# A change to a kernel

A Trainium2 kernel in Tile for eight cores. Each change is traced through the code before it is run; then its result is given, and at the end why.

## The reference

~~~python
import numpy as np
import jax
import jax.numpy as jnp
def _softmax(x, axis=-1):
    return jax.nn.softmax(x, axis=axis)
def _gelu(x):
    return jax.nn.gelu(x, approximate=True)
def _silu(x):
    return jax.nn.silu(x)
def _sigmoid(x):
    return jax.nn.sigmoid(x)
def _layernorm(x, axis=-1, eps=1e-5):
    m = jnp.mean(x, axis=axis, keepdims=True)
    v = jnp.var(x, axis=axis, keepdims=True)
    return (x - m) / jnp.sqrt(v + eps)
def _scatter_add(tgt, idx, src, axis=0):
    return tgt.at[idx].add(src)
def _segment_sum(src, seg, n):
    return jax.ops.segment_sum(src, seg, n)
kernel_name = 'mk_adj_preln_d2_adj_128_8f1b4a'
def setup_float32(seed: int = 0):
    np.random.seed(seed)
    _w = jnp.asarray
    def _rec_inputs():
        import jax
        import jax.numpy as jnp
        _gk = jax.random.key(0)
        x = 7.22e-05 + 1 * jax.random.normal(jax.random.fold_in(_gk, 1), (16, 1024, 128), jnp.float32)
        _a = jax.random.bernoulli(jax.random.fold_in(_gk, 2), 0.015625, (1024, 1024))
        _a = jnp.logical_or(_a, jnp.eye(1024, dtype=bool))
        _af = _a.astype(jnp.float32)
        _af = _af * jax.random.uniform(jax.random.fold_in(_gk, 3), (1024, 1024), jnp.float32, 0.05, 1)
        adj = _af
        return x, adj
    x, adj = _rec_inputs()
    def _L0_gnn_setup():
        import jax, jax.numpy as jnp
        import numpy as np
        B, N, C_IN, C_OUT = (8, 8192, 128, 128)
        key = jax.random.key(0)
        k1, k2, k3, k4 = jax.random.split(key, 4)
        stdv = 1.0 / np.sqrt(C_OUT)
        X = jax.random.normal(k1, (B, N, C_IN), dtype=jnp.float32)
        adj = jax.random.uniform(k2, (N, N), dtype=jnp.float32)
        weight = jax.random.uniform(k3, (C_IN, C_OUT), minval=-stdv, maxval=stdv, dtype=jnp.float32)
        bias = jax.random.uniform(k4, (C_OUT,), minval=-stdv, maxval=stdv, dtype=jnp.float32)
        return {'X': X, 'adj': adj, 'weight': weight, 'bias': bias}
    _L0_gnn_all = _L0_gnn_setup()
    _L0_gnn_in = {k: v for k, v in _L0_gnn_all.items() if k in ('weight', 'bias', )}
    del _L0_gnn_all
    def _L1_gnn_setup():
        import jax, jax.numpy as jnp
        import numpy as np
        B, N, D = (32, 1024, 128)
        TIME_STEP = 5
        key = jax.random.key(0)
        ks = jax.random.split(key, 12)
        s2 = 1.0 / np.sqrt(2 * D)
        s1 = 1.0 / np.sqrt(D)
        return {'input': jax.random.normal(ks[0], (B, N, D), jnp.float32), 'in_matrix': jax.random.uniform(ks[1], (N, N), jnp.float32), 'out_matrix': jax.random.uniform(ks[2], (N, N), jnp.float32), 'w3_w': jax.random.normal(ks[3], (D, 2 * D), jnp.float32) * s2, 'w3_b': jnp.zeros((D,), jnp.float32), 'u3_w': jax.random.normal(ks[4], (D, D), jnp.float32) * s1, 'u3_b': jnp.zeros((D,), jnp.float32), 'w4_w': jax.random.normal(ks[5], (D, 2 * D), jnp.float32) * s2, 'w4_b': jnp.zeros((D,), jnp.float32), 'w5_w': jax.random.normal(ks[6], (D, 2 * D), jnp.float32) * s2, 'w5_b': jnp.zeros((D,), jnp.float32), 'u5_w': jax.random.normal(ks[7], (D, D), jnp.float32) * s1, 'u5_b': jnp.zeros((D,), jnp.float32), 'time_step': TIME_STEP}
    _L1_gnn_all = _L1_gnn_setup()
    _L1_gnn_in = {k: v for k, v in _L1_gnn_all.items() if k in ('w3_w', 'w3_b', 'u3_w', 'u3_b', 'w4_w', 'w4_b', 'w5_w', 'w5_b', 'u5_w', 'u5_b', )}
    del _L1_gnn_all
    return {
        "x": x,
        "adj": adj,
        "L0_gnn_weight": _L0_gnn_in["weight"],
        "L0_gnn_bias": _L0_gnn_in["bias"],
        "L1_gnn_w3_w": _L1_gnn_in["w3_w"],
        "L1_gnn_w3_b": _L1_gnn_in["w3_b"],
        "L1_gnn_u3_w": _L1_gnn_in["u3_w"],
        "L1_gnn_u3_b": _L1_gnn_in["u3_b"],
        "L1_gnn_w4_w": _L1_gnn_in["w4_w"],
        "L1_gnn_w4_b": _L1_gnn_in["w4_b"],
        "L1_gnn_w5_w": _L1_gnn_in["w5_w"],
        "L1_gnn_w5_b": _L1_gnn_in["w5_b"],
        "L1_gnn_u5_w": _L1_gnn_in["u5_w"],
        "L1_gnn_u5_b": _L1_gnn_in["u5_b"],
    }
def reference_float32(x, adj, L0_gnn_weight, L0_gnn_bias, L1_gnn_w3_w, L1_gnn_w3_b, L1_gnn_u3_w, L1_gnn_u3_b, L1_gnn_w4_w, L1_gnn_w4_b, L1_gnn_w5_w, L1_gnn_w5_b, L1_gnn_u5_w, L1_gnn_u5_b):
    import jax
    import jax.numpy as jnp
    def _L0_gnn_ref(X, adj, weight, bias):
        import jax, jax.numpy as jnp
        import numpy as np
        B, N, C_IN, C_OUT = (8, 8192, 128, 128)
        support = jnp.einsum('bnc,co->bno', X, weight)
        out = jnp.einsum('nm,bmo->bno', adj, support)
        return out + bias
    def _L1_gnn_ref(input, in_matrix, out_matrix, w3_w, w3_b, u3_w, u3_b, w4_w, w4_b, w5_w, w5_b, u5_w, u5_b, time_step):
        import jax, jax.numpy as jnp
        import numpy as np
        B, N, D = (32, 1024, 128)
        TIME_STEP = 5
        def step(h, _):
            m_in = jnp.einsum('nm,bmd->bnd', in_matrix, h)
            m_out = jnp.einsum('nm,bmd->bnd', out_matrix, h)
            av = jnp.concatenate([m_in, m_out], axis=-1)
            u3 = h @ u3_w.T + u3_b
            z = jax.nn.sigmoid(av @ w3_w.T + w3_b + u3)
            r = jax.nn.sigmoid(av @ w4_w.T + w4_b + u3)
            hv = jnp.tanh(av @ w5_w.T + w5_b + (r * h @ u5_w.T + u5_b))
            h = (1.0 - z) * h + z * hv
            return (h, None)
        h, _ = jax.lax.scan(step, input, None, length=time_step)
        return h
    h = jnp.maximum(_layernorm(x, axis=-1), 0.0)
    x = x + _L0_gnn_ref(h, adj, L0_gnn_weight, L0_gnn_bias)
    h = jnp.maximum(_layernorm(x, axis=-1), 0.0)
    x = x + _L1_gnn_ref(h, adj, adj, L1_gnn_w3_w, L1_gnn_w3_b, L1_gnn_u3_w, L1_gnn_u3_b, L1_gnn_w4_w, L1_gnn_w4_b, L1_gnn_w5_w, L1_gnn_w5_b, L1_gnn_u5_w, L1_gnn_u5_b, 5)
    return x
_drawn_inputs = setup_float32
def setup_float32(seed=0):
    import zlib
    import numpy as np
    out = dict(_drawn_inputs(seed))
    spreads = {'L1_gnn_w3_b': (0.0, 0.1),
     'L1_gnn_u3_b': (0.0, 0.1),
     'L1_gnn_w4_b': (0.0, 0.8),
     'L1_gnn_w5_b': (0.0, 0.1),
     'L1_gnn_u5_b': (0.0, 0.1)}
    factors = {}
    for name, (base, spread) in spreads.items():
        noise = np.random.default_rng([zlib.crc32(name.encode()), seed]).standard_normal(out[name].shape)
        drawn = base * np.exp(spread * noise) if base else spread * noise
        out[name] = jnp.asarray(drawn.astype(out[name].dtype))
    for name, factor in factors.items():
        out[name] = (out[name] * factor).astype(out[name].dtype)
    return out
def setup_inputs():
    return {k: jnp.asarray(v).astype(jnp.bfloat16) for k, v in setup_float32(0).items()}
def reference(**inputs):
    out = reference_float32(**{k: v.astype(jnp.float32) for k, v in inputs.items()})
    return jax.tree.map(lambda v: v.astype(jnp.bfloat16), out)
~~~

## The kernel

This version passes the check below.

~~~python
from contextlib import ExitStack
from concourse import bass, mybir
from concourse.libnrt import ArmIdentity
from concourse.masks import make_identity
from concourse.kernels.custom_comms.operand import get_peer_info
BF = mybir.dt.bfloat16
F16 = mybir.dt.float16
F32 = mybir.dt.float32
ACT = mybir.ActivationFunctionType
ALU = mybir.AluOpType
EPS = 1e-5
N, D, NB, NT, NH = 1024, 128, 2, 8, 2
HN = N // NH
STEPS = 5
CORES = 8
ARMS = 128
def input_shard_spec():
    return {"x": (("core_a", "core_b", "hbm"), None, None)}
def kernel(tc, ins, outs):
    nc = tc.nc
    x, adj, out = ins["x"][:, :, :], ins["adj"][:, :], outs[0][:, :, :]
    with ExitStack() as es:
        cst = es.enter_context(tc.tile_pool(name="cst", bufs=1))
        wk = es.enter_context(tc.tile_pool(name="wk", bufs=3))
        ps = es.enter_context(tc.tile_pool(name="ps", bufs=2, space=bass.MemoryType.PSUM))
        ident = cst.tile([128, 128], BF, name="ident")
        make_identity(nc, ident[:])
        identh = cst.tile([128, 128], F16, name="identh")
        nc.gpsimd.tensor_copy(identh[:], ident[:])
        nhalf = cst.tile([128, NT], F32, name="nhalf")
        nc.gpsimd.memset(nhalf[:], -0.5)
        xs = [cst.tile([128, NT, D], BF, name=f"xs{b}") for b in range(NB)]
        adjn = [cst.tile([128, N], BF, name=f"adjn{t}") for t in range(NT)]
        adj_v = adj.rearrange("(p t) m -> p t m", t=NT)
        def load_x(eng, b):
            eng.dma_start(out=xs[b][:], in_=x[b].rearrange("(p t) d -> p t d", t=NT))
        load_x(nc.sync, 0)
        nc.scalar.dma_start(out=adjn[0][:], in_=adj_v[:, 0, :])
        nc.sync.dma_start(out=adjn[1][:], in_=adj_v[:, 1, :])
        load_x(nc.scalar, 1)
        for t in range(2, NT):
            (nc.sync if t % 2 == 0 else nc.scalar).dma_start(out=adjn[t][:], in_=adj_v[:, t, :])
        w0 = cst.tile([128, D], BF, name="w0")
        w3 = cst.tile([128, 2 * D], BF, name="w3")
        w4 = cst.tile([128, 2 * D], BF, name="w4")
        w5 = cst.tile([128, 2 * D], BF, name="w5")
        u3 = cst.tile([128, D], BF, name="u3")
        u5 = cst.tile([128, D], BF, name="u5")
        b0 = cst.tile([128, D], BF, name="b0")
        bias = cst.tile([128, 5], BF, name="bias")
        nc.sync.dma_start(out=b0[:], in_=ins["L0_gnn_bias"][:].rearrange("(a d) -> a d", a=1).broadcast_to([128, D]))
        for t, n in ((w0, "L0_gnn_weight"), (w4, "L1_gnn_w4_w"), (w3, "L1_gnn_w3_w"), (w5, "L1_gnn_w5_w"),
                     (u3, "L1_gnn_u3_w"), (u5, "L1_gnn_u5_w")):
            nc.sync.dma_start(out=t[:], in_=ins[n][:, :])
        for i, n in enumerate(("w3_b", "w4_b", "w5_b", "u3_b", "u5_b")):
            nc.sync.dma_start(out=bias[:, i:i + 1], in_=ins["L1_gnn_" + n][:].rearrange("(d a) -> d a", a=1))
        def ln_stats(src, n):
            st = wk.tile([128, n, 6], F32, name=f"st{n}")
            mv = wk.tile([128, n, 2], F32, name=f"mv{n}")
            ve = wk.tile([128, n], F32, name=f"ve{n}")
            rs = wk.tile([128, n], F32, name=f"rs{n}")
            nm = wk.tile([128, n], F32, name=f"nm{n}")
            for t in range(n):
                nc.vector.bn_stats(out=st[:, t, :], in_=src[:, t, :])
                nc.vector.bn_aggr(out=mv[:, t, :], in_=st[:, t, :])
            nc.vector.tensor_scalar_add(ve[:], mv[:, :, 1], EPS)
            nc.gpsimd.tensor_tensor(out=rs[:], in0=ve[:], in1=nhalf[:, :n], op=ALU.pow)
            nc.vector.scalar_tensor_tensor(out=nm[:], in0=mv[:, :, 0], scalar=-1.0, in1=rs[:], op0=ALU.mult, op1=ALU.mult)
            return rs, nm
        def norm_act(dst, src, rs, nm, t):
            nc.scalar.activation(out=dst, in_=src, func=ACT.Relu, bias=nm[:, t:t + 1], scale=rs[:, t:t + 1])
        def norm_ts(eng, dst, src, rs, nm, t):
            eng.tensor_scalar(dst, src, rs[:, t:t + 1], nm[:, t:t + 1], op0=ALU.mult, op1=ALU.add)
        h0 = [cst.tile([128, NT, D], BF, name=f"h0{b}") for b in range(NB)]
        for b in range(NB):
            rs, nm = ln_stats(xs[b], NT)
            eng = nc.vector if b == 0 else nc.gpsimd
            for t in range(4):
                norm_act(h0[b][:, t], xs[b][:, t], rs, nm, t)
            for t in range(4, NT):
                norm_ts(eng, h0[b][:, t], xs[b][:, t], rs, nm, t)
            eng.tensor_scalar_max(h0[b][:, 4:NT], h0[b][:, 4:NT], 0.0)
        adjT = [cst.tile([128, NT, 512], BF, name=f"adjT{hf}") for hf in range(NH)]
        for tn in range(NT):
            v = adjn[tn][:].rearrange("p (q t) -> p t q", t=NT)
            p = ps.tile([128, NT, 128], BF, name="T")
            for j in range(NT):
                nc.tensor.transpose(p[:, j], v[:, j], ident[:])
            d = adjT[tn // 4][:, :, (tn % 4) * 128:(tn % 4 + 1) * 128]
            if tn % 4 == 3:
                nc.scalar.copy(d, p[:])
            else:
                nc.vector.tensor_copy(d, p[:])
        xb = [cst.tile([128, NT, D], F32, name=f"xb{b}") for b in range(NB)]
        for b in range(NB):
            for t in range(NT):
                nc.gpsimd.tensor_add(xb[b][:, t], xs[b][:, t], b0[:])
        wT = {}
        w3s = cst.tile([128, D], F32, name="w3s")
        w4s = cst.tile([128, D], F32, name="w4s")
        wb = cst.tile([128, 5, D], F16, name="wb")
        nc.gpsimd.tensor_add(w3s[:], w3[:, 0:D], w3[:, D:2 * D])
        nc.gpsimd.tensor_add(w4s[:], w4[:, 0:D], w4[:, D:2 * D])
        nc.gpsimd.tensor_copy(wb[:, 0], w4s[:])
        nc.gpsimd.tensor_sub(wb[:, 1], w3s[:], w4s[:])
        nc.gpsimd.tensor_add(wb[:, 2], w5[:, 0:D], w5[:, D:2 * D])
        for i, (n, s, dt, idn) in enumerate((("w4", wb[:, 0], F16, identh), ("wd", wb[:, 1], F16, identh),
                                             ("w5", wb[:, 2], F16, identh), ("u3", u3[:], BF, ident), ("u5", u5[:], BF, ident))):
            p = ps.tile([128, 128], dt, name="T")
            nc.tensor.transpose(p[:], s, idn[:])
            wT[n] = cst.tile([128, 128], dt, name="wT" + n)
            nc.scalar.copy(wT[n][:], p[:])
        bz = cst.tile([128, 3], F32, name="bz")
        nc.gpsimd.tensor_add(bz[:, 0:1], bias[:, 0:1], bias[:, 3:4])
        nc.gpsimd.tensor_add(bz[:, 1:2], bias[:, 1:2], bias[:, 3:4])
        nc.gpsimd.tensor_add(bz[:, 2:3], bias[:, 2:3], bias[:, 4:5])
        def prop(hn, hf):
            m = ps.tile([128, HN], F32, name="M")
            for t in range(NT):
                nc.tensor.matmul(m[:], lhsT=hn[t // 4][:, t % 4, :], rhs=adjT[hf][:, t, :], start=(t == 0), stop=(t == NT - 1))
            mT = wk.tile([128, HN], BF, name="mT")
            nc.vector.tensor_copy(mT[:], m[:])
            return mT
        x1 = [[cst.tile([128, 4, D], F32, name=f"x1_{b}{hf}") for hf in range(NH)] for b in range(NB)]
        hN = [[[cst.tile([128, 4, D], F16, name=f"hN{i}{b}{hf}") for hf in range(NH)] for b in range(NB)] for i in range(2)]
        hT = [[cst.tile([128, HN], F16, name=f"hT{b}{hf}") for hf in range(NH)] for b in range(NB)]
        for b in range(NB):
            for hf in range(NH):
                mT = prop([h0[b][:, 0:4], h0[b][:, 4:8]], hf)
                p = ps.tile([128, 4, 128], F32, name="G")
                for j in range(4):
                    nc.tensor.matmul(p[:, j], lhsT=mT[:, j * 128:(j + 1) * 128], rhs=w0[:], start=True, stop=True)
                nc.vector.tensor_add(x1[b][hf][:], p[:], xb[b][:, hf * 4:hf * 4 + 4])
                rs, nm = ln_stats(x1[b][hf], 4)
                for t in range(4):
                    norm_act(hN[0][b][hf][:, t], x1[b][hf][:, t], rs, nm, t)
                p = ps.tile([128, 4, 128], F16, name="T")
                for j in range(4):
                    nc.tensor.transpose(p[:, j], hN[0][b][hf][:, j], identh[:])
                nc.vector.tensor_copy(hT[b][hf][:], p[:].rearrange("p a b -> p (a b)"))
        res = [[cst.tile([128, HN], BF, name=f"res{b}{hf}") for hf in range(NH)] for b in range(NB)]
        for s in range(STEPS):
            for b in range(NB):
                for hf in range(NH):
                    mT = prop([t[:] for t in hN[s % 2][b]], hf)
                    h = hT[b][hf][:]
                    G = ps.tile([128, HN], F32, name="G")
                    nc.tensor.matmul(G[:], lhsT=wT["u3"][:], rhs=h, start=True, stop=False)
                    nc.tensor.matmul(G[:], lhsT=wT["w4"][:], rhs=mT[:], start=False, stop=True)
                    r = wk.tile([128, HN], F16, name="r")
                    nc.scalar.activation(out=r[:], in_=G[:], func=ACT.Sigmoid, bias=bz[:, 1:2])
                    rh = wk.tile([128, HN], F16, name="rh")
                    nc.vector.tensor_mul(rh[:], r[:], h)
                    nc.tensor.matmul(G[:], lhsT=wT["wd"][:], rhs=mT[:], start=False, stop=True, skip_group_check=True)
                    z = wk.tile([128, HN], F16, name="z")
                    nc.scalar.activation(out=z[:], in_=G[:], func=ACT.Sigmoid, bias=bz[:, 0:1])
                    C = ps.tile([128, HN], F32, name="C")
                    nc.tensor.matmul(C[:], lhsT=wT["w5"][:], rhs=mT[:], start=True, stop=False)
                    nc.tensor.matmul(C[:], lhsT=wT["u5"][:], rhs=rh[:], start=False, stop=True)
                    hv = wk.tile([128, HN], F16, name="hv")
                    nc.scalar.activation(out=hv[:], in_=C[:], func=ACT.Tanh, bias=bz[:, 2:3])
                    df = wk.tile([128, HN], F16, name="df")
                    nc.vector.tensor_sub(df[:], hv[:], h)
                    nc.vector.tensor_mul(df[:], df[:], z[:])
                    nc.vector.tensor_add(h, df[:], h)
                    p = ps.tile([128, 4, 128], F16, name="T")
                    for j in range(4):
                        nc.tensor.transpose(p[:, j], hT[b][hf][:, j * 128:(j + 1) * 128], identh[:])
                    if s < STEPS - 1:
                        nc.vector.tensor_copy(hN[(s + 1) % 2][b][hf][:], p[:])
                    else:
                        nc.vector.tensor_add(res[b][hf][:].rearrange("p (t d) -> p t d", d=D), p[:], x1[b][hf][:])
        pa_of = {}
        for k in range(ARMS):
            a = ArmIdentity(k, n=ARMS)
            pa_of[a.logical] = a.pa
        every = [[cst.tile([128, CORES, HN], BF, name=f"every{b}{hf}") for hf in range(NH)] for b in range(NB)]
        out_v = out.rearrange("(r b) (p h f) d -> b h p r (f d)", b=NB, h=NH, f=4)
        with tc.collective(replica_groups=[list(range(CORES))], sems=4,
                           shared_outs=[every[b][hf][:] for b in range(NB) for hf in range(NH)]) as cc:
            for b in range(NB):
                for hf in range(NH):
                    sem = cc.sems[b * NH + hf]
                    for arm in tc.SwitchCoreId([mybir.EngineType.Pool, mybir.EngineType.SP], n=ARMS):
                        rank = arm.logical % CORES
                        root = pa_of[arm.logical - rank]
                        if rank:
                            peer = get_peer_info(arm.pa, root)
                            cc.remote_dma(every[b][hf][:, rank, :], res[b][hf][:], remote_sem=sem, pid=peer.peer_pid,
                                          routing_id=peer.peer_routing_id, dma_engine_mask=peer.peer_dma_mask)
                        else:
                            total = 0
                            cc.wait_entry_barrier(synchronizes=[])
                            for k in range(1, CORES):
                                total += bin(get_peer_info(pa_of[arm.logical + k], root).peer_dma_mask).count("1")
                            cc.wait_inc(sem, total, acquire=[every[b][hf][:]])
                            nc.sync.dma_start(out=out_v[b, hf, :, 0, :], in_=res[b][hf][:])
                            nc.sync.dma_start(out=out_v[b, hf, :, 1:, :], in_=every[b][hf][:, 1:, :])
~~~

## The check

Each version is built for the chip and then run in the instruction-level simulator with its race detector on. The run must end, and the outputs must be finite and agree with the reference within bounds. A version can fail by a data race, a semaphore race, a deadlock, NaN or inf, wrong values, a read of memory that it has not written, or a refusal by the build. The simulator fills memory that was never written with NaN and refuses most reads of bytes that still belong to an earlier tile. Tile gives a tile its slot at its first write; tiles of one tag take their slots in the order in which the code first writes them, while other ready work may be reordered; a deadlock over slots is found when the kernel is built.

## Change 1, to the kernel above

~~~diff
--- before.py
+++ after.py
@@ -8,6 +8,7 @@
 F32 = mybir.dt.float32
 ACT = mybir.ActivationFunctionType
 ALU = mybir.AluOpType
+ENG = mybir.EngineType
 EPS = 1e-5
 N, D, NB, NT, NH = 1024, 128, 2, 8, 2
 HN = N // NH
@@ -19,27 +20,16 @@
 def kernel(tc, ins, outs):
     nc = tc.nc
     x, adj, out = ins["x"][:, :, :], ins["adj"][:, :], outs[0][:, :, :]
+    pe, dve, act, pool, sp = nc.tensor, nc.vector, nc.scalar, nc.gpsimd, nc.sync
     with ExitStack() as es:
         cst = es.enter_context(tc.tile_pool(name="cst", bufs=1))
         wk = es.enter_context(tc.tile_pool(name="wk", bufs=3))
-        ps = es.enter_context(tc.tile_pool(name="ps", bufs=2, space=bass.MemoryType.PSUM))
-        ident = cst.tile([128, 128], BF, name="ident")
-        make_identity(nc, ident[:])
-        identh = cst.tile([128, 128], F16, name="identh")
-        nc.gpsimd.tensor_copy(identh[:], ident[:])
-        nhalf = cst.tile([128, NT], F32, name="nhalf")
-        nc.gpsimd.memset(nhalf[:], -0.5)
+        ps = es.enter_context(tc.tile_pool(name="ps", bufs=1, space=bass.MemoryType.PSUM))
+        es.enter_context(tc.manual_schedule(engines={ENG.PE, ENG.DVE, ENG.Activation, ENG.Pool, ENG.SP}))
         xs = [cst.tile([128, NT, D], BF, name=f"xs{b}") for b in range(NB)]
         adjn = [cst.tile([128, N], BF, name=f"adjn{t}") for t in range(NT)]
         adj_v = adj.rearrange("(p t) m -> p t m", t=NT)
-        def load_x(eng, b):
-            eng.dma_start(out=xs[b][:], in_=x[b].rearrange("(p t) d -> p t d", t=NT))
-        load_x(nc.sync, 0)
-        nc.scalar.dma_start(out=adjn[0][:], in_=adj_v[:, 0, :])
-        nc.sync.dma_start(out=adjn[1][:], in_=adj_v[:, 1, :])
-        load_x(nc.scalar, 1)
-        for t in range(2, NT):
-            (nc.sync if t % 2 == 0 else nc.scalar).dma_start(out=adjn[t][:], in_=adj_v[:, t, :])
+        x_v = x.rearrange("b (p t) d -> b p t d", t=NT)
         w0 = cst.tile([128, D], BF, name="w0")
         w3 = cst.tile([128, 2 * D], BF, name="w3")
         w4 = cst.tile([128, 2 * D], BF, name="w4")
@@ -48,151 +38,417 @@
         u5 = cst.tile([128, D], BF, name="u5")
         b0 = cst.tile([128, D], BF, name="b0")
         bias = cst.tile([128, 5], BF, name="bias")
-        nc.sync.dma_start(out=b0[:], in_=ins["L0_gnn_bias"][:].rearrange("(a d) -> a d", a=1).broadcast_to([128, D]))
+        sp.dma_start(out=xs[0][:, 0:4], in_=x_v[0, :, 0:4])
+        sp.dma_start(out=xs[0][:, 4:8], in_=x_v[0, :, 4:8])
+        for t in range(4):
+            sp.dma_start(out=adjn[t][:], in_=adj_v[:, t, :])
+        sp.dma_start(out=xs[1][:], in_=x_v[1])
+        for t in range(4, NT):
+            sp.dma_start(out=adjn[t][:], in_=adj_v[:, t, :])
+        sp.dma_start(out=b0[:], in_=ins["L0_gnn_bias"][:].rearrange("(a d) -> a d", a=1).broadcast_to([128, D]))
         for t, n in ((w0, "L0_gnn_weight"), (w4, "L1_gnn_w4_w"), (w3, "L1_gnn_w3_w"), (w5, "L1_gnn_w5_w"),
                      (u3, "L1_gnn_u3_w"), (u5, "L1_gnn_u5_w")):
-            nc.sync.dma_start(out=t[:], in_=ins[n][:, :])
+            sp.dma_start(out=t[:], in_=ins[n][:, :])
         for i, n in enumerate(("w3_b", "w4_b", "w5_b", "u3_b", "u5_b")):
-            nc.sync.dma_start(out=bias[:, i:i + 1], in_=ins["L1_gnn_" + n][:].rearrange("(d a) -> d a", a=1))
-        def ln_stats(src, n):
-            st = wk.tile([128, n, 6], F32, name=f"st{n}")
-            mv = wk.tile([128, n, 2], F32, name=f"mv{n}")
-            ve = wk.tile([128, n], F32, name=f"ve{n}")
-            rs = wk.tile([128, n], F32, name=f"rs{n}")
-            nm = wk.tile([128, n], F32, name=f"nm{n}")
-            for t in range(n):
-                nc.vector.bn_stats(out=st[:, t, :], in_=src[:, t, :])
-                nc.vector.bn_aggr(out=mv[:, t, :], in_=st[:, t, :])
-            nc.vector.tensor_scalar_add(ve[:], mv[:, :, 1], EPS)
-            nc.gpsimd.tensor_tensor(out=rs[:], in0=ve[:], in1=nhalf[:, :n], op=ALU.pow)
-            nc.vector.scalar_tensor_tensor(out=nm[:], in0=mv[:, :, 0], scalar=-1.0, in1=rs[:], op0=ALU.mult, op1=ALU.mult)
-            return rs, nm
-        def norm_act(dst, src, rs, nm, t):
-            nc.scalar.activation(out=dst, in_=src, func=ACT.Relu, bias=nm[:, t:t + 1], scale=rs[:, t:t + 1])
-        def norm_ts(eng, dst, src, rs, nm, t):
-            eng.tensor_scalar(dst, src, rs[:, t:t + 1], nm[:, t:t + 1], op0=ALU.mult, op1=ALU.add)
-        h0 = [cst.tile([128, NT, D], BF, name=f"h0{b}") for b in range(NB)]
-        for b in range(NB):
-            rs, nm = ln_stats(xs[b], NT)
-            eng = nc.vector if b == 0 else nc.gpsimd
-            for t in range(4):
-                norm_act(h0[b][:, t], xs[b][:, t], rs, nm, t)
-            for t in range(4, NT):
-                norm_ts(eng, h0[b][:, t], xs[b][:, t], rs, nm, t)
-            eng.tensor_scalar_max(h0[b][:, 4:NT], h0[b][:, 4:NT], 0.0)
-        adjT = [cst.tile([128, NT, 512], BF, name=f"adjT{hf}") for hf in range(NH)]
-        for tn in range(NT):
+            sp.dma_start(out=bias[:, i:i + 1], in_=ins["L1_gnn_" + n][:].rearrange("(d a) -> d a", a=1))
+        eps = cst.tile([128, 1], F32, name="eps")
+        warm = cst.tile([128, 1], F32, name="warm")
+        dve.memset(eps[:], EPS)
+        act.activation(out=warm[:], in_=eps[:], func=ACT.Sqrt)
+        ident = cst.tile([128, 128], BF, name="ident")
+        make_identity(nc, ident[:])
+        identh = cst.tile([128, 128], F16, name="identh")
+        pool.tensor_copy(identh[:], ident[:])
+        class LN:
+            def __init__(self, src, dst, n):
+                self.src, self.dst, self.n = src, dst, n
+                self.st = wk.tile([128, n, 6], F32, name=f"st{n}")
+                self.mv = wk.tile([128, n, 2], F32, name=f"mv{n}")
+                self.sd = wk.tile([128, n], F32, name=f"sd{n}")
+                self.rs = wk.tile([128, n], F32, name=f"rs{n}")
+                self.nm = wk.tile([128, n], F32, name=f"nm{n}")
+            def stats(self, ts):
+                for t in ts:
+                    dve.bn_stats(out=self.st[:, t, :], in_=self.src[:, t, :])
+                for t in ts:
+                    dve.bn_aggr(out=self.mv[:, t, :], in_=self.st[:, t, :])
+            def sqrt(self):
+                act.activation(out=self.sd[:], in_=self.mv[:, :, 1], func=ACT.Sqrt, bias=eps[:])
+            def coef(self):
+                dve.reciprocal(self.rs[:], self.sd[:])
+                dve.scalar_tensor_tensor(out=self.nm[:], in0=self.mv[:, :, 0], scalar=-1.0, in1=self.rs[:],
+                                         op0=ALU.mult, op1=ALU.mult)
+            def norm_act(self, ts):
+                for t in ts:
+                    act.activation(out=self.dst[:, t], in_=self.src[:, t], func=ACT.Relu,
+                                   bias=self.nm[:, t:t + 1], scale=self.rs[:, t:t + 1])
+            def norm_ts(self, eng, ts):
+                for t in ts:
+                    eng.tensor_scalar(self.dst[:, t], self.src[:, t], self.rs[:, t:t + 1], self.nm[:, t:t + 1],
+                                      op0=ALU.mult, op1=ALU.add)
+            def relu(self, a, b):
+                dve.tensor_scalar_max(self.dst[:, a:b], self.dst[:, a:b], 0.0)
+        adjT = [cst.tile([128, NT, HN], BF, name=f"adjT{hf}") for hf in range(NH)]
+        tp = {}
+        def adj_t(tn):
             v = adjn[tn][:].rearrange("p (q t) -> p t q", t=NT)
-            p = ps.tile([128, NT, 128], BF, name="T")
+            tp[tn] = ps.tile([128, NT, 128], BF, name=f"tp{tn}", tag=("T0", "T1", "C0", "C1")[tn % 4])
             for j in range(NT):
-                nc.tensor.transpose(p[:, j], v[:, j], ident[:])
+                pe.transpose(tp[tn][:, j], v[:, j], ident[:])
+        def adj_c(tn, eng):
             d = adjT[tn // 4][:, :, (tn % 4) * 128:(tn % 4 + 1) * 128]
-            if tn % 4 == 3:
-                nc.scalar.copy(d, p[:])
+            if eng is act:
+                act.copy(d, tp[tn][:])
             else:
-                nc.vector.tensor_copy(d, p[:])
+                dve.tensor_copy(d, tp[tn][:])
+        M, G, C, T = {}, {}, {}, {}
+        mTs = {}
+        def prop(hn, b, c, ks, tag, lo=0, w=HN):
+            if (b, c) not in M:
+                M[b, c] = ps.tile([128, w], F32, name=f"M{b}{c}", tag=tag)
+            for k in ks:
+                pe.matmul(M[b, c][:], lhsT=hn(k), rhs=adjT[lo // HN][:, k, lo % HN:lo % HN + w], start=(k == 0), stop=(k == NT - 1))
+        def m_copy(eng, b, c, w=HN):
+            mTs[b, c] = wk.tile([128, w], BF, name=f"mT{w}")
+            if eng is act:
+                act.copy(mTs[b, c][:], M.pop((b, c))[:])
+            else:
+                dve.tensor_copy(mTs[b, c][:], M.pop((b, c))[:])
+        h0 = [cst.tile([128, NT, D], F16, name=f"h0{b}") for b in range(NB)]
         xb = [cst.tile([128, NT, D], F32, name=f"xb{b}") for b in range(NB)]
-        for b in range(NB):
-            for t in range(NT):
-                nc.gpsimd.tensor_add(xb[b][:, t], xs[b][:, t], b0[:])
+        ln = [LN(xs[b], h0[b], NT) for b in range(NB)]
+        h0k = [lambda k, b=b: h0[b][:, k] for b in range(NB)]
+        ln[0].stats(range(0, 4))
+        ln[0].stats(range(4, 8))
+        adj_t(0)
+        adj_c(0, act)
+        ln[0].sqrt()
+        adj_t(1)
+        adj_c(1, dve)
+        ln[0].coef()
+        ln[0].norm_act(range(0, 4))
+        ln[0].norm_ts(pool, (6, 7))
+        ln[0].norm_ts(dve, (4, 5))
+        adj_t(2)
+        adj_c(2, dve)
+        adj_t(3)
+        ln[0].relu(4, 8)
+        adj_c(3, dve)
+        prop(h0k[0], 0, 0, range(0, 4), "M0")
+        ln[1].stats(range(0, 4))
+        adj_t(4)
+        adj_c(4, act)
+        ln[1].stats(range(4, 8))
+        prop(h0k[0], 0, 0, range(4, 8), "M0")
+        adj_t(5)
+        ln[1].sqrt()
+        adj_c(5, dve)
+        ln[1].coef()
+        m_copy(act, 0, 0)
+        adj_t(6)
+        adj_c(6, dve)
+        ln[1].norm_ts(pool, range(4, 8))
+        adj_t(7)
+        adj_c(7, dve)
+        ln[1].norm_act(range(0, 4))
+        ln[1].relu(4, 8)
+        x1 = [[cst.tile([128, 4, D], F32, name=f"x1_{b}{hf}") for hf in range(NH)] for b in range(NB)]
+        hN = [[cst.tile([128, 4, D], F16, name=f"hN{b}{hf}") for hf in range(NH)] for b in range(NB)]
+        hT = [[cst.tile([128, HN], F16, name=f"hT{b}{hf}") for hf in range(NH)] for b in range(NB)]
+        Wp = {}
+        def w0_mm(b, hf):
+            Wp[b, hf] = ps.tile([128, 4, D], F32, name=f"Wp{b}{hf}", tag=f"G{hf}")
+            mT = mTs.pop((b, hf))
+            for j in range(4):
+                pe.matmul(Wp[b, hf][:, j], lhsT=mT[:, j * 128:(j + 1) * 128], rhs=w0[:], start=True, stop=True)
+        ln2 = {}
+        def x1_add(b, hf):
+            dve.tensor_add(x1[b][hf][:], Wp[b, hf][:], xb[b][:, hf * 4:hf * 4 + 4])
+            l = ln2[b, hf] = LN(x1[b][hf], hN[b][hf], 4)
+            l.stats(range(4))
+            l.sqrt()
+            l.coef()
+            l.norm_act(range(4))
+        def to_hT_pe(b, hf):
+            T[b, hf] = ps.tile([128, 4, 128], F16, name=f"Ta{b}{hf}", tag=f"T{hf}")
+            for j in range(4):
+                pe.transpose(T[b, hf][:, j], hN[b][hf][:, j], identh[:])
+        def to_hT_copy(b, hf):
+            dve.tensor_copy(hT[b][hf][:], T.pop((b, hf))[:].rearrange("p a b -> p (a b)"))
         wT = {}
+        wb = cst.tile([128, 3, D], F16, name="wb")
         w3s = cst.tile([128, D], F32, name="w3s")
         w4s = cst.tile([128, D], F32, name="w4s")
-        wb = cst.tile([128, 5, D], F16, name="wb")
-        nc.gpsimd.tensor_add(w3s[:], w3[:, 0:D], w3[:, D:2 * D])
-        nc.gpsimd.tensor_add(w4s[:], w4[:, 0:D], w4[:, D:2 * D])
-        nc.gpsimd.tensor_copy(wb[:, 0], w4s[:])
-        nc.gpsimd.tensor_sub(wb[:, 1], w3s[:], w4s[:])
-        nc.gpsimd.tensor_add(wb[:, 2], w5[:, 0:D], w5[:, D:2 * D])
-        for i, (n, s, dt, idn) in enumerate((("w4", wb[:, 0], F16, identh), ("wd", wb[:, 1], F16, identh),
-                                             ("w5", wb[:, 2], F16, identh), ("u3", u3[:], BF, ident), ("u5", u5[:], BF, ident))):
-            p = ps.tile([128, 128], dt, name="T")
-            nc.tensor.transpose(p[:], s, idn[:])
-            wT[n] = cst.tile([128, 128], dt, name="wT" + n)
-            nc.scalar.copy(wT[n][:], p[:])
         bz = cst.tile([128, 3], F32, name="bz")
-        nc.gpsimd.tensor_add(bz[:, 0:1], bias[:, 0:1], bias[:, 3:4])
-        nc.gpsimd.tensor_add(bz[:, 1:2], bias[:, 1:2], bias[:, 3:4])
-        nc.gpsimd.tensor_add(bz[:, 2:3], bias[:, 2:3], bias[:, 4:5])
-        def prop(hn, hf):
-            m = ps.tile([128, HN], F32, name="M")
-            for t in range(NT):
-                nc.tensor.matmul(m[:], lhsT=hn[t // 4][:, t % 4, :], rhs=adjT[hf][:, t, :], start=(t == 0), stop=(t == NT - 1))
-            mT = wk.tile([128, HN], BF, name="mT")
-            nc.vector.tensor_copy(mT[:], m[:])
-            return mT
-        x1 = [[cst.tile([128, 4, D], F32, name=f"x1_{b}{hf}") for hf in range(NH)] for b in range(NB)]
-        hN = [[[cst.tile([128, 4, D], F16, name=f"hN{i}{b}{hf}") for hf in range(NH)] for b in range(NB)] for i in range(2)]
-        hT = [[cst.tile([128, HN], F16, name=f"hT{b}{hf}") for hf in range(NH)] for b in range(NB)]
-        for b in range(NB):
-            for hf in range(NH):
-                mT = prop([h0[b][:, 0:4], h0[b][:, 4:8]], hf)
-                p = ps.tile([128, 4, 128], F32, name="G")
-                for j in range(4):
-                    nc.tensor.matmul(p[:, j], lhsT=mT[:, j * 128:(j + 1) * 128], rhs=w0[:], start=True, stop=True)
-                nc.vector.tensor_add(x1[b][hf][:], p[:], xb[b][:, hf * 4:hf * 4 + 4])
-                rs, nm = ln_stats(x1[b][hf], 4)
-                for t in range(4):
-                    norm_act(hN[0][b][hf][:, t], x1[b][hf][:, t], rs, nm, t)
-                p = ps.tile([128, 4, 128], F16, name="T")
-                for j in range(4):
-                    nc.tensor.transpose(p[:, j], hN[0][b][hf][:, j], identh[:])
-                nc.vector.tensor_copy(hT[b][hf][:], p[:].rearrange("p a b -> p (a b)"))
-        res = [[cst.tile([128, HN], BF, name=f"res{b}{hf}") for hf in range(NH)] for b in range(NB)]
+        def xb_pool(b, hf):
+            pool.tensor_add(xb[b][:, hf * 4:hf * 4 + 4], xs[b][:, hf * 4:hf * 4 + 4],
+                            b0[:].rearrange("p (a d) -> p a d", a=1).broadcast_to([128, 4, D]))
+        def w_pool():
+            pool.tensor_add(w4s[:], w4[:, 0:D], w4[:, D:2 * D])
+            pool.tensor_add(w3s[:], w3[:, 0:D], w3[:, D:2 * D])
+            pool.tensor_copy(wb[:, 0], w4s[:])
+            pool.tensor_sub(wb[:, 1], w3s[:], w4s[:])
+            pool.tensor_add(wb[:, 2], w5[:, 0:D], w5[:, D:2 * D])
+            pool.tensor_add(bz[:, 0:1], bias[:, 0:1], bias[:, 3:4])
+            pool.tensor_add(bz[:, 1:2], bias[:, 1:2], bias[:, 3:4])
+            pool.tensor_add(bz[:, 2:3], bias[:, 2:3], bias[:, 4:5])
+        def w_pe():
+            ph = ps.tile([128, 3, 128], F16, name="wph", tag="C0")
+            pb = ps.tile([128, 2, 128], BF, name="wpb", tag="C1")
+            for i in range(3):
+                pe.transpose(ph[:, i], wb[:, i], identh[:])
+            for i, u in enumerate((u3, u5)):
+                pe.transpose(pb[:, i], u[:], ident[:])
+            wh = cst.tile([128, 3, 128], F16, name="wh")
+            ub = cst.tile([128, 2, 128], BF, name="ub")
+            act.copy(wh[:], ph[:])
+            act.copy(ub[:], pb[:])
+            for i, n in enumerate(("w4", "wd", "w5")):
+                wT[n] = wh[:, i]
+            wT["u3"], wT["u5"] = ub[:, 0], ub[:, 1]
+        xb_pool(0, 0)
+        prop(h0k[0], 0, 1, range(0, 4), "M1")
+        w0_mm(0, 0)
+        xb_pool(0, 1)
+        x1_add(0, 0)
+        prop(h0k[0], 0, 1, range(4, 8), "M1")
+        m_copy(act, 0, 1)
+        xb_pool(1, 0)
+        w_pool()
+        prop(h0k[1], 1, 0, range(0, 4), "M0")
+        w0_mm(0, 1)
+        x1_add(0, 1)
+        prop(h0k[1], 1, 0, range(4, 8), "M0")
+        m_copy(act, 1, 0)
+        xb_pool(1, 1)
+        prop(h0k[1], 1, 1, range(0, 4), "M1")
+        w0_mm(1, 0)
+        to_hT_pe(0, 0)
+        to_hT_copy(0, 0)
+        x1_add(1, 0)
+        prop(h0k[1], 1, 1, range(4, 8), "M1")
+        m_copy(act, 1, 1)
+        w_pe()
+        class Unit:
+            def __init__(self, b, c, lo=None, w=HN, tags=None):
+                self.b, self.c, self.w = b, c, w
+                self.lo = c * HN if lo is None else lo
+                self.tags = tags or (f"M{c}", f"G{c}", f"C{c}", f"T{c}")
+                o = self.lo % HN
+                self.h = hT[b][self.lo // HN][:, o:o + w]
+            def wt(self, n, dt=F16):
+                return wk.tile([128, self.w], dt, name=f"{n}{self.w}")
+            def prop(self, ks):
+                prop(lambda k: hN[self.b][k // 4][:, k % 4], self.b, self.c, ks, self.tags[0], self.lo, self.w)
+            def mc(self, eng=None):
+                m_copy(eng or dve, self.b, self.c, self.w)
+                self.mT = mTs.pop((self.b, self.c))
+            def gu(self):
+                self.G = ps.tile([128, self.w], F32, name=f"G{self.b}{self.c}", tag=self.tags[1])
+                pe.matmul(self.G[:], lhsT=wT["u3"], rhs=self.h, start=True, stop=False)
+            def g4(self):
+                pe.matmul(self.G[:], lhsT=wT["w4"], rhs=self.mT[:], start=False, stop=True)
+            def c5(self):
+                self.C = ps.tile([128, self.w], F32, name=f"C{self.b}{self.c}", tag=self.tags[2])
+                pe.matmul(self.C[:], lhsT=wT["w5"], rhs=self.mT[:], start=True, stop=False)
+            def r(self):
+                self.rt = self.wt("r")
+                act.activation(out=self.rt[:], in_=self.G[:], func=ACT.Sigmoid, bias=bz[:, 1:2])
+            def rh(self):
+                self.rht = self.wt("rh")
+                dve.tensor_mul(self.rht[:], self.rt[:], self.h)
+            def cu(self):
+                pe.matmul(self.C[:], lhsT=wT["u5"], rhs=self.rht[:], start=False, stop=True)
+            def gd(self):
+                pe.matmul(self.G[:], lhsT=wT["wd"], rhs=self.mT[:], start=False, stop=True, skip_group_check=True)
+            def th(self):
+                self.hv = self.wt("hv")
+                act.activation(out=self.hv[:], in_=self.C[:], func=ACT.Tanh, bias=bz[:, 2:3])
+            def z(self):
+                self.zt = self.wt("z")
+                act.activation(out=self.zt[:], in_=self.G[:], func=ACT.Sigmoid, bias=bz[:, 0:1])
+            def sub(self):
+                self.df = self.wt("df")
+                dve.tensor_sub(self.df[:], self.hv[:], self.h)
+            def upd(self):
+                dve.tensor_mul(self.df[:], self.df[:], self.zt[:])
+                dve.tensor_add(self.h, self.df[:], self.h)
+            def t(self):
+                nt = self.w // 128
+                self.T = ps.tile([128, nt, 128], F16, name=f"T{self.b}{self.c}", tag=self.tags[3])
+                for j in range(nt):
+                    pe.transpose(self.T[:, j], self.h[:, j * 128:(j + 1) * 128], identh[:])
+            def hc(self):
+                dve.tensor_copy(hN[self.b][self.c][:], self.T[:])
+            def keep(self):
+                self.a = self.wt("a")
+                dve.tensor_mul(self.a[:], self.zt[:], self.h)
+                dve.tensor_sub(self.a[:], self.h, self.a[:])
+            def zhv(self):
+                dve.tensor_mul(self.hv[:], self.zt[:], self.hv[:])
+            def t_sum(self):
+                nt = self.w // 128
+                self.T = ps.tile([128, nt, 128], F32, name=f"Ts{self.b}{self.c}", tag=self.tags[3])
+                for j in range(nt):
+                    sl = slice(j * 128, (j + 1) * 128)
+                    pe.matmul(self.T[:, j], lhsT=self.a[:, sl], rhs=identh[:], start=True, stop=False)
+                    pe.matmul(self.T[:, j], lhsT=self.hv[:, sl], rhs=identh[:], start=False, stop=True)
+            def fin(self):
+                nt, t0 = self.w // 128, self.lo // 128
+                self.res = cst.tile([128, self.w], BF, name=f"res{self.b}{self.c}")
+                dve.tensor_add(self.res[:].rearrange("p (t d) -> p t d", d=D), self.T[:],
+                               x1[self.b][t0 // 4][:, t0 % 4:t0 % 4 + nt])
+        def gates(u0, u1, prev=None):
+            if prev:
+                prev[0].t()
+            u0.gu()
+            u0.g4()
+            u1.gu()
+            if prev:
+                prev[1].t()
+            u0.c5()
+            u1.g4()
+            u1.c5()
+        LO, HI = range(0, 4), range(4, 8)
+        prev = None
         for s in range(STEPS):
             for b in range(NB):
-                for hf in range(NH):
-                    mT = prop([t[:] for t in hN[s % 2][b]], hf)
-                    h = hT[b][hf][:]
-                    G = ps.tile([128, HN], F32, name="G")
-                    nc.tensor.matmul(G[:], lhsT=wT["u3"][:], rhs=h, start=True, stop=False)
-                    nc.tensor.matmul(G[:], lhsT=wT["w4"][:], rhs=mT[:], start=False, stop=True)
-                    r = wk.tile([128, HN], F16, name="r")
-                    nc.scalar.activation(out=r[:], in_=G[:], func=ACT.Sigmoid, bias=bz[:, 1:2])
-                    rh = wk.tile([128, HN], F16, name="rh")
-                    nc.vector.tensor_mul(rh[:], r[:], h)
-                    nc.tensor.matmul(G[:], lhsT=wT["wd"][:], rhs=mT[:], start=False, stop=True, skip_group_check=True)
-                    z = wk.tile([128, HN], F16, name="z")
-                    nc.scalar.activation(out=z[:], in_=G[:], func=ACT.Sigmoid, bias=bz[:, 0:1])
-                    C = ps.tile([128, HN], F32, name="C")
-                    nc.tensor.matmul(C[:], lhsT=wT["w5"][:], rhs=mT[:], start=True, stop=False)
-                    nc.tensor.matmul(C[:], lhsT=wT["u5"][:], rhs=rh[:], start=False, stop=True)
-                    hv = wk.tile([128, HN], F16, name="hv")
-                    nc.scalar.activation(out=hv[:], in_=C[:], func=ACT.Tanh, bias=bz[:, 2:3])
-                    df = wk.tile([128, HN], F16, name="df")
-                    nc.vector.tensor_sub(df[:], hv[:], h)
-                    nc.vector.tensor_mul(df[:], df[:], z[:])
-                    nc.vector.tensor_add(h, df[:], h)
-                    p = ps.tile([128, 4, 128], F16, name="T")
-                    for j in range(4):
-                        nc.tensor.transpose(p[:, j], hT[b][hf][:, j * 128:(j + 1) * 128], identh[:])
-                    if s < STEPS - 1:
-                        nc.vector.tensor_copy(hN[(s + 1) % 2][b][hf][:], p[:])
-                    else:
-                        nc.vector.tensor_add(res[b][hf][:].rearrange("p (t d) -> p t d", d=D), p[:], x1[b][hf][:])
+                if s == STEPS - 1 and b == NB - 1:
+                    break
+                u0, u1 = Unit(b, 0), Unit(b, 1)
+                u0.prop(LO)
+                u1.prop(LO)
+                if prev:
+                    for p in prev:
+                        p.cu()
+                        p.gd()
+                        p.th()
+                        p.z()
+                elif b == 0:
+                    w0_mm(1, 1)
+                    to_hT_pe(0, 1)
+                    to_hT_copy(0, 1)
+                    x1_add(1, 1)
+                u0.prop(HI)
+                if prev:
+                    prev[0].sub()
+                    prev[0].upd()
+                u0.mc()
+                u1.prop(HI)
+                if prev:
+                    prev[1].sub()
+                    prev[1].upd()
+                u1.mc()
+                gates(u0, u1, prev)
+                u0.r()
+                u1.r()
+                if prev:
+                    prev[0].hc()
+                u0.rh()
+                if prev:
+                    prev[1].hc()
+                elif b == 0:
+                    to_hT_pe(1, 0)
+                    to_hT_copy(1, 0)
+                    to_hT_pe(1, 1)
+                    to_hT_copy(1, 1)
+                u1.rh()
+                prev = (u0, u1)
         pa_of = {}
         for k in range(ARMS):
             a = ArmIdentity(k, n=ARMS)
             pa_of[a.logical] = a.pa
-        every = [[cst.tile([128, CORES, HN], BF, name=f"every{b}{hf}") for hf in range(NH)] for b in range(NB)]
-        out_v = out.rearrange("(r b) (p h f) d -> b h p r (f d)", b=NB, h=NH, f=4)
-        with tc.collective(replica_groups=[list(range(CORES))], sems=4,
-                           shared_outs=[every[b][hf][:] for b in range(NB) for hf in range(NH)]) as cc:
-            for b in range(NB):
-                for hf in range(NH):
-                    sem = cc.sems[b * NH + hf]
-                    for arm in tc.SwitchCoreId([mybir.EngineType.Pool, mybir.EngineType.SP], n=ARMS):
-                        rank = arm.logical % CORES
-                        root = pa_of[arm.logical - rank]
-                        if rank:
-                            peer = get_peer_info(arm.pa, root)
-                            cc.remote_dma(every[b][hf][:, rank, :], res[b][hf][:], remote_sem=sem, pid=peer.peer_pid,
-                                          routing_id=peer.peer_routing_id, dma_engine_mask=peer.peer_dma_mask)
-                        else:
-                            total = 0
-                            cc.wait_entry_barrier(synchronizes=[])
-                            for k in range(1, CORES):
-                                total += bin(get_peer_info(pa_of[arm.logical + k], root).peer_dma_mask).count("1")
-                            cc.wait_inc(sem, total, acquire=[every[b][hf][:]])
-                            nc.sync.dma_start(out=out_v[b, hf, :, 0, :], in_=res[b][hf][:])
-                            nc.sync.dma_start(out=out_v[b, hf, :, 1:, :], in_=every[b][hf][:, 1:, :])
+        out_v = out.rearrange("(r b) (p t) d -> b p r (t d)", b=NB, t=NT)
+        pieces = [(0, 0, 0, HN), (0, 1, HN, HN), (1, 0, 0, HN), (1, 2, HN, HN // 2), (1, 3, HN + HN // 2, HN // 2)]
+        every = [cst.tile([128, CORES, p[3]], BF, name=f"every{i}") for i, p in enumerate(pieces)]
+        cc = es.enter_context(tc.collective(replica_groups=[list(range(CORES))], sems=len(pieces),
+                                            shared_outs=[e[:] for e in every]))
+        def gather(i, u):
+            b, _, lo, w = pieces[i]
+            sem = cc.sems[i]
+            for arm in tc.SwitchCoreId([ENG.Pool, ENG.SP], n=ARMS):
+                rank = arm.logical % CORES
+                root = pa_of[arm.logical - rank]
+                if rank:
+                    peer = get_peer_info(arm.pa, root)
+                    cc.remote_dma(every[i][:, rank, :], u.res[:], remote_sem=sem, pid=peer.peer_pid,
+                                  routing_id=peer.peer_routing_id, dma_engine_mask=peer.peer_dma_mask)
+                else:
+                    if i == 0:
+                        cc.wait_entry_barrier(synchronizes=[])
+                    total = sum(bin(get_peer_info(pa_of[arm.logical + k], root).peer_dma_mask).count("1") for k in range(1, CORES))
+                    cc.wait_inc(sem, total, acquire=[every[i][:]])
+                    sp.dma_start(out=out_v[b, :, 0, lo:lo + w], in_=u.res[:])
+                    sp.dma_start(out=out_v[b, :, 1:, lo:lo + w], in_=every[i][:, 1:, :])
+        a0, a1 = prev
+        u0 = Unit(1, 0)
+        q2 = Unit(1, 2, HN, HN // 2, ("M1", "G1", "C1", "T1"))
+        q3 = Unit(1, 3, HN + HN // 2, HN // 2, ("M0", "M1", "M0", "T0"))
+        u0.prop(range(0, 6))
+        a0.cu()
+        a0.gd()
+        a0.th()
+        a0.z()
+        u0.prop(range(6, 8))
+        u0.mc()
+        a1.cu()
+        a1.gd()
+        a1.th()
+        a1.z()
+        q2.prop(range(0, 8))
+        a0.sub()
+        a0.upd()
+        q2.mc()
+        u0.gu()
+        u0.g4()
+        u0.c5()
+        u0.r()
+        a0.t()
+        a1.sub()
+        a1.upd()
+        u0.rh()
+        a0.fin()
+        gather(0, a0)
+        q2.gu()
+        q2.g4()
+        q2.c5()
+        q2.r()
+        q3.prop(range(0, 4))
+        a1.t()
+        u0.gd()
+        u0.cu()
+        q2.rh()
+        u0.z()
+        u0.th()
+        a1.fin()
+        gather(1, a1)
+        q3.prop(range(4, 8))
+        q3.mc()
+        q2.gd()
+        q2.cu()
+        q2.z()
+        q2.th()
+        q3.gu()
+        q3.g4()
+        q3.c5()
+        q3.r()
+        u0.keep()
+        u0.zhv()
+        u0.t_sum()
+        q3.rh()
+        q3.gd()
+        q3.cu()
+        q3.z()
+        q3.th()
+        u0.fin()
+        gather(2, u0)
+        q2.keep()
+        q2.zhv()
+        q2.t_sum()
+        q3.keep()
+        q2.fin()
+        gather(3, q2)
+        q3.zhv()
+        q3.t_sum()
+        q3.fin()
+        gather(4, q3)
~~~

### Trace

1. Hunks in the diff's order.
 - Header: `ENG` and engine aliases; pool `ps` goes to `bufs=1`; `manual_schedule` covers five engines.
 - Loads: all on `sp`, with `xs[0]` in two pieces.
 - `eps`, `warm`, `ident`, `identh`; class `LN` (ACT Sqrt, then DVE reciprocal) replaces the Pool pow.
 - `adj_t`/`adj_c`: tags T0, T1, C0, C1. `prop`/`m_copy`: tags M0, M1, dicts `M` and `mTs`.
 - `h0` becomes F16. `w0_mm` uses G0, G1; `to_hT_pe` uses T0, T1; `w_pe` uses C0, C1.
 - `Unit` and `gates`; `hN` loses its double buffer; the tail is split into `u0`, `q2`, `q3`.
 - Collective: five pieces, five semaphores, `gather` between compute steps, entry barrier only at `i == 0`.

2. PSUM space. The tags are T0, T1, C0, C1, M0, M1, G0, G1, eight with `bufs=1`. The largest tile is 2 KiB per partition (`[128, 8, 128]` BF, `[128, 512]` F32). Eight one-bank slots fill the 8 banks that the Trainium skill's PSUM page gives, exactly.

3. Does any tag get a first write before its previous tile's last reader is issued? With code order on each engine that could deadlock.
 - T0: `tp[0]` is read by `adj_c(0, act)` before `adj_t(4)`; `tp[4]` by `adj_c(4)` before `to_hT_pe(0, 0)`. T1 follows the same pattern with 1 and 5.
 - C0: `tp[2]`, `tp[6]`, then `wph`, copied by ACT, then the first `c5`. C1 matches.
 - G1: `Wp01` is read in `x1_add(0, 1)`, `Wp11` in `x1_add(1, 1)`, then `u1.gu()`.
 - Middle trip s=2, b=1: `prev[0].z()` reads G0 before `u0.gu()`, `th()` reads C0 before `u0.c5()`, and `hc()` of the previous trip read T0 before `prev[0].t()`.
 - Tail: `q3` takes G from M1 after `q2.mc()`, C from M0 after `q3.mc()`, and T from T0 after `u0.fin()`.
 Every earlier reader is printed before the next first write, so no slot cycle appears.

4. Is the single `hN` overwritten too early? Units of (s, b) read `hN[b]`; the matching `hc()` runs one trip later, after those props. In the tail, `u0`, `q2` and `q3` read `hN[1]`, last written by `hc()` of units (3,1) in trip (4,0). No later write to `hN[1]` exists.

5. `wk` slots: `mT512` has three. At most two are live when a new one comes, since `gd()` of both previous units precedes `u0.mc()` in the loop, and `a0.gd()` precedes `u0.mc()` in the tail. In the prologue the fourth, `mT` (1,1), needs the slot of (0,0), read by `w0_mm(0, 0)` earlier.

6. Accumulation flags: `gu` starts, `g4` adds, `r` reads, `gd` adds with `start=False`. The bank holds only G, so no other start clears its bits, and the skill's PSUM page allows a synchronised read of a partial sum. `t_sum` starts each column block and finishes it before the next start in that bank, so a cleared bit belongs only to finished blocks.

7. LN algebra: `sqrt(var + eps)` with `bias=eps[:]`, then reciprocal, then `nm = -mean * rs`. It equals the former pow -0.5 up to rounding. Operands sit in SBUF and Pool touches no PSUM.

8. Which adjacency half does each `prop` read? The signature is `def prop(hn, b, c, ks, tag, lo=0, w=HN)` and the operand is `rhs=adjT[lo // HN][:, k, lo % HN:lo % HN + w]`. `c` serves only as dict key and name.
 - `Unit.prop` passes `self.lo`: for c=1 that is 512, so `adjT[1][:, k, 0:512]`. For `q3`, lo=768 gives `adjT[1][:, k, 256:512]`. These are right.
 - The layer-0 call `prop(h0k[0], 0, 1, range(0, 4), "M1")` passes no `lo`. With lo=0 it reads `adjT[0 // 512]` = `adjT[0][:, k, 0:512]`. Its second call, range(4, 8), does the same.
 - `prop(h0k[1], 1, 1, ...)`, both calls, also reads `adjT[0]`.

9. Does another line restore half 1? `adj_c` writes `adjT[tn // 4]`, so tn 4..7 (destination nodes p*8+4 to p*8+7) land only in `adjT[1]`. The old call `prop([...], hf)` used `adjT[hf]`. In the new code `M[0,1]` therefore equals `M[0,0]`, and `mTs[0,1]` equals `mTs[0,0]`. `w0_mm(0, 1)` gives `Wp01` the same values as `Wp00`, and `x1_add(0, 1)` adds them to `xb[0][:, 4:8]`. Nodes 4..7 of each group of eight get the aggregated term of nodes 0..3. The same holds for batch 1.

10. Size of the error: `x1` enters both the second layernorm and the final residual in `fin()`. A row of adj has its diagonal plus about 16 random entries of 0.05 to 1, so the wrong term has the magnitude of the term itself, order one, on half of all output rows. It is finite and far beyond rounding. The error also enters `hN`, and from there every step's props.

11. Remaining places, briefly.
 - `out_v` puts node p*8+t at column t*128+d, which matches `res` for pieces lo = 0, 512 and 768.
 - `every[i]` is `[128, 8, w]`, and each piece has its own semaphore and its own `wait_inc`.
 - After `gather(0)` neither Pool nor SP feeds later compute, so their waits block nothing else.
 - For the root the entry barrier is waited once, in the first root arm, ahead of the later ones. The helper's internals are not printed, and nothing printed shows a failure there.
 - Operand types: F16 against BF16 matmuls occur with written operands. `wh` and `ub` are written by `act.copy` before the first `gu`, and `ident` before `adj_t(0)`.

12. Weighing: slots, buffers, flags and output layout close. The default `lo=0` in the four layer-0 calls for half 1 is certain on every schedule and yields finite, wrong numbers. The forecast is a build and run that end, followed by a mismatch against the reference on the rows of half 1 and, through later propagation, elsewhere.

Verdict before the run: it gives wrong values (chance of passing: 3 in 100).

### Result

The version gave wrong values.

~~~text
AssertionError: relative error 4.222114e-01 > 2e-2
assert 0.42221142735311956 < 0.02
~~~

## Trying a fix

Steps 8 and 9 found this fault. The relative error 4.222114e-01, against the bound 2e-2, fits half 1 of both batches being aggregated through `adjT[0]`. The four layer-0 calls with `c` equal to 1 have to pass `lo=HN`, as `Unit.prop` passes `self.lo`.

~~~diff
--- before.py
+++ after.py
@@ -208,9 +208,9 @@
             wT["u3"], wT["u5"] = ub[:, 0], ub[:, 1]
         xb_pool(0, 0)
-        prop(h0k[0], 0, 1, range(0, 4), "M1")
+        prop(h0k[0], 0, 1, range(0, 4), "M1", HN)
         w0_mm(0, 0)
         xb_pool(0, 1)
         x1_add(0, 0)
-        prop(h0k[0], 0, 1, range(4, 8), "M1")
+        prop(h0k[0], 0, 1, range(4, 8), "M1", HN)
         m_copy(act, 0, 1)
         xb_pool(1, 0)
@@ -222,10 +222,10 @@
         m_copy(act, 1, 0)
         xb_pool(1, 1)
-        prop(h0k[1], 1, 1, range(0, 4), "M1")
+        prop(h0k[1], 1, 1, range(0, 4), "M1", HN)
         w0_mm(1, 0)
         to_hT_pe(0, 0)
         to_hT_copy(0, 0)
         x1_add(1, 0)
-        prop(h0k[1], 1, 1, range(4, 8), "M1")
+        prop(h0k[1], 1, 1, range(4, 8), "M1", HN)
         m_copy(act, 1, 1)
         w_pe()
~~~

With `lo` at 512 the operand becomes `adjT[1][:, k, 0:512]`, written by `adj_c(4)` to `adj_c(7)`, all printed before the first patched call. Tile widths, tags and start flags stay as they were, so the eight PSUM banks still suffice. The half-0 calls rightly keep `lo=0`. What remains is a numerical slip in the recurrence or the tail that the large error hid; the recounted order shows none. Chance of passing: 92 in 100.

The patched version passed the check.

The pass confirms that the wrong layer-0 half was the only fault the check met; the patched version was not run on a chip. The patch cures the fault by changing the operand address and gives up no part of the change. The words "have to pass `lo=HN`" are too strong: `prop` needs the right offset, and an argument at each call is one way to supply it. The single run took all four changed lines together, so it proves none alone.

## Why change 1 failed

The rule comes from the code: `prop` takes the adjacency half from `lo` alone, and `c` names the tile without selecting any data. Before the change the layer-0 calls passed `hf`, and `rhs=adjT[hf][:, t, :]` used that same index to pick the half, so no call could leave it out. A chip would compute the same wrong values, since the operand address itself is wrong.

The trace in hindsight. The forecast was right, and by the real cause: steps 8 and 9 decided it by comparing the layer-0 calls with `Unit.prop` and `adj_c`.

Step 5 holds. In the prologue `m_copy(act, 1, 1)` stands after the `w0_mm` calls of all three earlier tiles, and the second `prop` call for its tile, `range(4, 8)`, follows them on the same engine. In the loop only u0's tile is live when `u1.mc()` comes. In the tail `a1.gd()` follows `u0.mc()`, so a1's tile is the one still live there; the count of at most two stands and three slots suffice.

The pass of the patched version settles the doubts on slots, flags and the collective in the simulator. In step 11 the remark on the entry barrier rested on helper internals not printed. Its words "in the first root arm" are inexact: the test `if i == 0` puts the barrier in every root arm of `gather(0)`, so each root core waits for it once.

To carry over. When a helper shared by two phases gains a defaulted offset in place of an index, evaluate the offset at every call that omits it, and check that it still selects the intended buffer.
